# A change to a kernel

A Trainium2 kernel in raw Bass. Each change is traced through the code before it is run; then its result is given, and at the end why.

## The inputs

The reference program's inputs, by name, type and shape:

~~~text
x: float32 [6250, 256]
src: int32 [100000]
dst: int32 [100000]
edge_attr_64: float32 [100000, 64]
edge_type_6: int32 [100000]
edge_weight: float32 [100000]
node_type_3: int32 [6250]
L0_gnn_ln_g: float32 [256]
L0_gnn_ln_b: float32 [256]
L0_gnn_Wq: float32 [256, 256]
L0_gnn_bq: float32 [256]
L0_gnn_Wk: float32 [256, 256]
L0_gnn_bk: float32 [256]
L0_gnn_Wv: float32 [256, 256]
L0_gnn_bv: float32 [256]
L0_gnn_Wo: float32 [256, 256]
L0_gnn_bo: float32 [256]
L0_gnn_Wdk: float32 [256, 64]
L0_gnn_bdk: float32 [256]
L0_gnn_Wdv: float32 [256, 64]
L0_gnn_bdv: float32 [256]
L1_gnn_Wk: float32 [3, 256, 256]
L1_gnn_bk: float32 [3, 256]
L1_gnn_Wq: float32 [3, 256, 256]
L1_gnn_bq: float32 [3, 256]
L1_gnn_Wv: float32 [3, 256, 256]
L1_gnn_bv: float32 [3, 256]
L1_gnn_Wa: float32 [3, 256, 256]
L1_gnn_ba: float32 [3, 256]
L1_gnn_rel_pri: float32 [6, 4]
L1_gnn_rel_att: float32 [6, 4, 64, 64]
L1_gnn_rel_msg: float32 [6, 4, 64, 64]
L1_gnn_skip: float32 [3]
L1_gnn_ln_g: float32 [3, 256]
L1_gnn_ln_b: float32 [3, 256]
~~~

## The kernel

This version passes the check below. Parts that the changes do not touch are left out, as marked.

~~~python
from contextlib import ExitStack
import numpy as np
import concourse.bass as bass
from concourse import mybir
F32 = mybir.dt.float32
F32R = mybir.dt.float32r
BF16 = mybir.dt.bfloat16
I32 = mybir.dt.int32
ALU = mybir.AluOpType
ACT = mybir.ActivationFunctionType
AX = mybir.AxisListType.X
ds = bass.ds
P = 128
N, E, D, R = 6250, 100000, 256, 64
TYPES, RELS, HEADS = 3, 6, 4
DK = D // HEADS
HALF = D // P
EPS = 1e-5
CUTOFF = 5.0
SUB = 21
SEG = SUB * RELS
PER_GROUP = 6
# ... lines 23 to 27 left out
MINIS = E // MINI
# ... lines 29 to 31 left out
T0, T1 = 4, 3
CH0, CH1 = T0 * P, T1 * P
U = 8
BIG = 2.0 ** 100
FLOOR = -1e25
MIN_STEPS = 3
PARTS = 3
Q_ROW = PARTS * D + 2
SUB_ROWS, SUB_COLS = 100, 3
# ... lines 41 to 44 left out
    def slot(self, depth):
        return self.off % depth
# ... lines 47 to 57 left out
def wait(eng, sem, item, lag=0, per=1, extra=0):
    value = item.count(lag, per, extra)
    if not (isinstance(value, int) and value <= 0):
        eng.wait_ge(sem, value)
# ... lines 62 to 85 left out
def run_chunks(eng, steps, stages):
    most = max(lag for lag, _ in stages)
    for s in range(2 * U):
        for lag, f in stages:
            if s >= lag:
                f(Item(s // U, s % U - lag, U))
    with eng.Fori(2, steps) as i:
        for u in range(U):
            for lag, f in stages:
                f(Item(i, u - lag, U))
    for e in range(most):
        for lag, f in stages:
            if e < lag:
                f(Item(steps, e - lag, U))
def halves(ap):
    return ap.rearrange("(c p) n -> p c n", p=P)
def build(nc, x, rec, edge_feat_t, node_type, w0, out):
    with ExitStack() as top:
        def sem(name):
            return nc.alloc_semaphore(name=name)
        def sems(name, n):
            return [sem(f"{name}{k}") for k in range(n)]
        def keep(name, shape, dt=F32):
            return top.enter_context(nc.sbuf_tensor(name, shape, dt))
# ... lines 110 to 122 left out
        ident = keep("ident", [P, P])
        iota = keep("iota", [P, GROUP])
        eps, one, minus_big = keep("eps", [P, 1]), keep("one", [P, 1]), keep("minus_big", [P, 1])
# ... lines 126 to 129 left out
        before = nc.snapshot_sems()
# ... lines 131 to 135 left out
        c.update(w1=w1, w1_loaded=w1_loaded)
# ... lines 137 to 142 left out
def prepare(nc, c):
    sem = c["sem"]
    w0 = c["w0"]
    with ExitStack() as ctx:
        def sb(name, shape, dt=F32):
            return ctx.enter_context(nc.sbuf_tensor(name, shape, dt))
# ... lines 149 to 159 left out
        junk = sb("junk", [SUB_ROWS, MINIS])
# ... lines 161 to 173 left out
        with nc.Block() as block:
# ... lines 175 to 197 left out
            def _(act):
                act.wait_ge(clipped, 1)
                act.wait_ge(filled, 1)
                act.activation(cosine[:], clip[:], ACT.Sin, bias=half_pi[:],
                               scale=-float(np.pi) / CUTOFF).then_inc(cosine_ready, 1)
# ... lines 203 to 268 left out
def nodes_0(nc, c):
    sem, sems = c["sem"], c["sems"]
    w0 = c["w0"]
    UN = 4
    with ExitStack() as ctx:
        def sb(name, shape, dt=F32):
            return ctx.enter_context(nc.sbuf_tensor(name, shape, dt))
        def ps(name, shape):
            return ctx.enter_context(nc.psum_tensor(name, shape, F32))
# ... lines 278 to 311 left out
        held = sem("node0_held")
        with nc.Block() as block:
# ... lines 314 to 358 left out
            def _(act):
                act.wait_ge(w_loaded, 80)
                def root(a):
                    def f(it):
                        k = it.slot(4)
                        wait(act, mean_ready[a], it)
                        wait(act, shift_ready[a], it, 4)
                        act.activation(std[a][k][:], mv[a][k][:, 1:2], ACT.Sqrt,
                                       bias=c["eps"][0:GROUP, :]).then_inc(std_ready[a], 1)
                    return f
                def relu(it):
# ... lines 370 to 373 left out
                    act.activation(hs[k][:], xs[k][:], ACT.Relu, bias=shift[0][k][:],
                                   scale=rstd[0][k][:]).then_inc(h_ready, 1)
                def norm(it):
# ... lines 377 to 379 left out
                    act.activation(xn[k][:], hs[k][:], ACT.Identity, bias=shift[1][k][:],
                                   scale=rstd[1][k][:]).then_inc(xn_ready, 1)
                def affine(it):
# ... lines 383 to 385 left out
                    for j in range(HALF):
                        act.activation(xnT[k][:, j, :], xnT_p[k % 2][:, j, :], ACT.Identity, bias=beta_t[:, j:j + 1],
                                       scale=gamma_t[:, j:j + 1]).then_inc(xnT_ready, 1)
# ... lines 389 to 412 left out
                    def f(it):
                        k = it.slot(4)
                        if a == 0:
                            wait_slot(dve, x_loaded, it)
                        else:
                            wait(dve, h_ready, it)
                        dve.bn_stats(stat[a][k][:], src[k][:]).then_inc(stat_ready[a], 1)
                    return f
                def moments(a):
                    def f(it):
                        k = it.slot(4)
                        wait(dve, stat_ready[a], it)
                        dve.sem_inc(held, 1)
                        wait(dve, shift_ready[a], it, 4)
                        dve.sem_inc(held, 1)
                        dve.bn_aggr(mv[a][k][:], stat[a][k][:]).then_inc(mean_ready[a], 1)
                    return f
                def inverse(a):
                    def f(it):
                        k = it.slot(4)
                        wait(dve, std_ready[a], it)
                        wait(dve, h_ready if a == 0 else xn_ready, it, 4)
                        dve.reciprocal(rstd[a][k][:], std[a][k][:]).then_inc(rstd_ready[a], 1)
                    return f
                def offset(a):
                    def f(it):
                        k = it.slot(4)
                        wait(dve, rstd_ready[a], it)
                        dve.scalar_tensor_tensor(shift[a][k][:], mv[a][k][:, 0:1], -1.0, rstd[a][k][:],
                                                 ALU.mult, ALU.mult).then_inc(shift_ready[a], 1)
# ... lines 443 to 484 left out
def edges_0(nc, c):
    sem, sems = c["sem"], c["sems"]
    w0 = c["w0"]
    with ExitStack() as ctx:
        def sb(name, shape, dt=F32):
            return ctx.enter_context(nc.sbuf_tensor(name, shape, dt))
        def ps(name, shape):
            return ctx.enter_context(nc.psum_tensor(name, shape, F32))
# ... lines 493 to 506 left out
        hot = [sb(f"hot{k}", [P, T0, GROUP]) for k in range(4)]
        hotT = [sb(f"hotT{k}", [GROUP, T0, P], BF16) for k in range(2)]
# ... lines 509 to 516 left out
        qe_p = ps("qe_p", [P, T0, D])
        hotT_p = ps("hotT_p", [GROUP, T0, P])
        sum_p = ps("sum_p", [GROUP, 2, D])
# ... lines 520 to 523 left out
        local_ready, hot_ready = sem("local_ready"), sem("hot_ready")
        hotT_turned, hotT_ready = sem("hotT_turned"), sem("hotT_ready")
# ... lines 526 to 529 left out
        stored, held = sem("total_stored"), sem("edge0_held")
# ... lines 531 to 533 left out
        with nc.Block() as block:
            @block.sync
            def _(sp):
                sp.wait_ge(filled, 1)
                sp.dma_start(w_raw[0:R, :], w0["w_edge"]).then_inc(w_loaded, 16)
                for row in (R, LAST):
                    sp.dma_start(w_raw[row:row + 1, :], w0["b_edge"]).then_inc(w_loaded, 16)
                steps = chunk_steps(sp, c["steps0"])
# ... lines 542 to 546 left out
                def load(it):
# ... lines 548 to 557 left out
                    sp.sem_inc(held, 1)
# ... lines 559 to 575 left out
                def store(it):
# ... lines 577 to 579 left out
                    sp.sem_inc(held, 1)
                    wait(sp, stored, it, 1, per=16)
                    sp.sem_inc(held, 1)
                    sp.dma_start(c["agg_d"][ds(b * GROUP, GROUP), :], total[k][:]).then_inc(stored, 16)
                run_chunks(sp, steps, ((0, load), (5, store)))
                sp.wait_ge(stored, Item(steps, -1, U).count(per=16))
                sp.sem_inc(held, 1)
                sp.wait_ge(c["w1_loaded"], 16 * len(c["w1"]))
            @block.gpsimd
            def _(pool):
                steps = chunk_steps(pool, c["steps0"])
                def gather(it):
                    k = it.slot(U)
                    wait_slot(pool, loaded, it, LOADS)
                    pool.sem_inc(held, 1)
                    wait(pool, msg_ready, it, U)
                    pool.sem_inc(held, 1)
# ... lines 597 to 601 left out
                def split_rest(it):
                    k, s = it.slot(2), it.slot(U)
                    wait(pool, lead_ready, it, per=2)
                    pool.sem_inc(held, 1)
                    wait(pool, gates_summed, it, 2, per=T0)
                    pool.sem_inc(held, 1)
# ... lines 608 to 611 left out
            def _(act):
                steps = chunk_steps(act, c["steps0"])
                def split_lead(it):
                    k, s = it.slot(2), it.slot(U)
                    wait_slot(act, loaded, it, LOADS)
                    wait(act, gates_summed, it, 2, per=T0)
                    act.copy(parts[k][0:R, :], feat[s][:]).then_inc(lead_ready, 1)
                    act.copy(lead[k][0:R, :], feat[s][:]).then_inc(lead_ready, 1)
                def hot_out(it):
                    k = it.slot(2)
                    wait(act, hotT_turned, it)
                    wait(act, qe_ready, it, 2)
                    act.copy(hotT[k][:], hotT_p[:]).then_inc(hotT_ready, 1)
# ... lines 625 to 637 left out
            def _(dve):
# ... lines 639 to 654 left out
                steps = chunk_steps(dve, c["steps0"])
                def locate(it):
# ... lines 657 to 661 left out
                    wait(dve, hot_ready, it, 2)
                    dve.tensor_scalar(local[k][:], rec[s][:, :, 1], first_of(s), None,
                                      ALU.subtract).then_inc(local_ready, 1)
                def one_hot(it):
                    wait(dve, local_ready, it)
                    wait(dve, msg_summed, it, 4)
                    dve.tensor_tensor(hot[it.slot(4)][:],
                                      c["iota"][:].rearrange("p (o n) -> p o n", o=1).to_broadcast([P, T0, GROUP]),
                                      local[it.slot(2)][:].rearrange("p (t o) -> p t o", o=1).to_broadcast(
                                          [P, T0, GROUP]), ALU.is_equal).then_inc(hot_ready, 1)
                def q_times_k(it):
# ... lines 673 to 675 left out
                    dve.tensor_tensor(qk[k][:], qe_p[:], kv[s][:, :, 0:D], ALU.mult).then_inc(qk_ready, 1)
                def scores(it):
                    k = it.slot(2)
                    wait(dve, gates_ready, it, per=T0)
                    dve.sem_inc(held, 1)
                    wait(dve, qk_ready, it)
                    dve.sem_inc(held, 1)
# ... lines 683 to 686 left out
                def add_total(it):
                    k, s = it.slot(2), it.slot(U)
                    wait(dve, msg_summed, it)
                    wait(dve, stored, it, U, per=16)
                    wait(dve, total_ready, it, 1)
                    dve.scalar_tensor_tensor(total[s][:], total[it.prev().slot(U)][:], keep[s][:],
                                             sum_p[:, k, :], ALU.mult, ALU.add).then_inc(total_ready, 1)
                def weights(it):
# ... lines 695 to 708 left out
            def _(pe):
                pe.wait_ge(w_ready, 1)
                steps = chunk_steps(pe, c["steps0"])
                def turn(it):
                    wait(pe, hot_ready, it)
                    wait(pe, hotT_ready, it, 1)
                    for t in range(T0):
                        ins = pe.transpose(hotT_p[:, t, :], hot[it.slot(4)][:, t, :], c["ident"][:])
                    ins.then_inc(hotT_turned, 1)
# ... lines 718 to 726 left out
                def q_of_edges(it):
                    k, s = it.slot(2), it.slot(U)
                    wait(pe, hotT_ready, it)
# ... lines 730 to 744 left out
def nodes_1(nc, c):
    sem, sems = c["sem"], c["sems"]
    w0 = c["w0"]
    UN = 4
    KINDS = TYPES * HALF
    with ExitStack() as ctx:
        def sb(name, shape, dt=F32):
            return ctx.enter_context(nc.sbuf_tensor(name, shape, dt))
        def ps(name, shape):
            return ctx.enter_context(nc.psum_tensor(name, shape, F32))
# ... lines 755 to 761 left out
        bias = [sb(f"b_kvq{k}", [GROUP, 3 * D]) for k in range(4)]
# ... lines 763 to 800 left out
        held = sem("node1_held")
        LOADS = 4
        with nc.Block() as block:
            @block.sync
            def _(sp):
                def load(it):
# ... lines 807 to 809 left out
                    sp.sem_inc(held, 1)
                    wait(sp, kinds_ready, it, 4)
                    sp.sem_inc(held, 1)
# ... lines 813 to 842 left out
            def _(pool):
                def gather(it):
                    k = it.slot(4)
                    wait_slot(pool, loaded, it, LOADS)
                    pool.sem_inc(held, 1)
                    wait(pool, q_ready, it, 4)
                    pool.sem_inc(held, 1)
# ... lines 850 to 859 left out
            def _(act):
                act.copy(w_lead[:], w_raw[:]).then_inc(w_lead_ready, 1)
                act.wait_ge(scaled, RELS * HALF)
                act.copy(a_lead[:], a_raw[:]).then_inc(w_lead_ready, 1)
                def agg_out(it):
# ... lines 865 to 867 left out
                    act.copy(aggT[k][:], aggT_p).then_inc(aggT_ready, 1)
                def root(it):
# ... lines 870 to 872 left out
                    act.activation(std[k][:], mv[k][:, 1:2], ACT.Sqrt, bias=c["eps"][0:GROUP, :]).then_inc(std_ready, 1)
                def relu(it):
# ... lines 875 to 879 left out
                    act.activation(h1[k][:], x1[k][:], ACT.Relu, bias=shift[k][:], scale=rstd[k][:]).then_inc(h1_ready, 1)
                def h_lead(it):
# ... lines 882 to 884 left out
                    act.copy(hT_lead[k][:], hT[k][:]).then_inc(hT_lead_ready, 1)
                def q_lead(it):
# ... lines 887 to 889 left out
                    act.copy(qT_lead[k][:], qT_p).then_inc(qT_lead_ready, 1)
                def rel_first_part(it):
# ... lines 892 to 895 left out
                    for pair in range(PAIRS):
                        act.copy(qrel[k][:, 2 * pair:2 * pair + 2, 0, :], rel_p[pair][:]).then_inc(rel_first, 1)
                def rel_second_part(it):
                    k = it.slot(2)
                    wait(act, rel_left, it)
                    act.copy(qrel[k][:, :, 1, :], qrel_rest[k][:]).then_inc(rel_second, 1)
# ... lines 902 to 904 left out
            def _(dve):
# ... lines 906 to 921 left out
                def residual(it):
# ... lines 923 to 926 left out
                    dve.tensor_tensor(x1[k][:], agg_p[0:GROUP, 1, :], xh[k][:], ALU.add).then_inc(x1_ready, 1)
# ... lines 928 to 930 left out
                    dve.sem_inc(held, 1)
                    wait(dve, shift_ready, it, 4)
                    dve.sem_inc(held, 1)
                    dve.bn_aggr(mv[k][:], stat[k][:]).then_inc(mean_ready, 1)
                def scale(it):
# ... lines 936 to 956 left out
                def kvq_out(it):
# ... lines 958 to 962 left out
                    dve.tensor_tensor(kv[k][:], kv_p[:], bias[k][:, 0:2 * D], ALU.add).then_inc(kv_ready, 1)
                    wait(dve, q_summed, it)
                    wait(dve, qT_turned, it, 2)
                    dve.tensor_tensor(q[it.slot(2)][:], q_p[0:GROUP, 0, :], bias[k][:, 2 * D:3 * D],
                                      ALU.add).then_inc(q_ready, 1)
# ... lines 968 to 984 left out
            def _(pe):
# ... lines 986 to 1006 left out
                def project(it):
# ... lines 1008 to 1019 left out
                    sum_parts(kv_p[:], slice(0, 2 * D)).then_inc(kv_summed, 1)
                    wait(pe, qT_split, it, 1)
                    sum_parts(q_p[0:GROUP, 0, :], slice(2 * D, 3 * D)).then_inc(q_summed, 1)
                def turn_q(it):
                    wait(pe, q_ready, it)
                    for j in range(HALF):
                        ins = pe.transpose(qT_p[:, j, :], q[it.slot(2)][:, j * P:(j + 1) * P],
                                           c["ident"][0:GROUP, 0:GROUP])
                    ins.then_inc(qT_turned, 1)
                def relate(it):
# ... lines 1030 to 1032 left out
                    for pair in range(PAIRS):
                        rels = slice(2 * pair, 2 * pair + 2)
# ... lines 1035 to 1041 left out
                                        (7, relate)), UN)
def edges_1(nc, c):
    sem, sems = c["sem"], c["sems"]
    w0 = c["w0"]
    Q1_ROW = PARTS * D
    with ExitStack() as ctx:
        def sb(name, shape, dt=F32):
            return ctx.enter_context(nc.sbuf_tensor(name, shape, dt))
        def ps(name, shape, dt=F32):
# ... lines 1051 to 1069 stand in the diff
        peak_rest = [sb(f"peak_rest{k}", [SEG, HEADS]) for k in range(2)]
# ... lines 1071 to 1095 stand in the diff
        LOADS = 3
        with nc.Block() as block:
# ... lines 1098 to 1104 stand in the diff
                used = [sp.alloc_register(f"used1{k}") for k in range(U)]
                sp.reg_mov(blk, 0)
                sp.reg_mov(k_in, 0)
                def load(it):
                    k = it.slot(U)
                    b = sp.snap(blk, min_val=0, max_val=SUBS)
                    sp.reg_load((first, n), c["runs1"][0:1, ds(b, 1), :])
                    sp.reg_mul(at, k_in, CH1 // MINI)
                    sp.reg_add(at, at, first)
                    sp.reg_mul(at, at, MINI)
                    edge = sp.snap(at, min_val=0, max_val=EP - CH1)
# ... lines 1116 to 1119 left out
                    wait(sp, acc_ready, it, U)
                    sp.sem_inc(held, 1)
                    sp.dma_start(rec[k][:], c["rec_d"][ds(edge, CH1), :].rearrange("(p t) f -> p t f", t=T1)
                                 ).then_inc(loaded[k], 16)
                    sp.dma_start(qrel[k][:], c["qrel_d"][ds(sub * SEG, SEG), :]).then_inc(loaded[k], 16)
                    sp.dma_start(par[k][:], w0["par1"][ds(flag * P, P), ds(sub * 2, 2)]).then_inc(loaded[k], 16)
# ... lines 1126 to 1132 left out
                def store(it):
                    k = it.slot(U)
                    b = sp.snap(used[k], min_val=0, max_val=SUBS)
                    wait(sp, acc_ready, it)
                    sp.sem_inc(held, 1)
                    wait(sp, stored, it, 1, per=16)
                    sp.sem_inc(held, 1)
# ... lines 1140 to 1142 left out
                sp.wait_ge(stored, Item(steps, -1, U).count(per=16))
                sp.sem_inc(held, 1)
            @block.gpsimd
            def _(pool):
                pool.wait_ge(filled, U + 1)
                steps = chunk_steps(pool, c["steps1"])
                def gather(ts):
                    def f(it):
                        k = it.slot(U)
                        if ts[0] == 0:
                            wait_slot(pool, loaded, it, LOADS)
                            pool.sem_inc(held, 1)
                            wait(pool, wv_ready, it, U)
                            pool.sem_inc(held, 1)
                        for t in ts:
                            pool.indirect_dma_start(
                                kv[k][:, t, :], None, c["kv1_d"],
                                bass.IndirectOffsetOnAxis(ap=rec[k][:, t, 0:1].bitcast(I32), axis=0)
                            ).then_inc(gathered[k], 16)
                    return f
                def lead_part(j):
                    def f(it):
                        k = it.slot(2)
                        if j == 0:
                            hold(pool, held, score_ready, it.count())
                            wait(pool, partsT_turned, it, 2)
                            pool.sem_inc(held, 1)
                        else:
                            hold(pool, held, split_ready, it.count(1, 4, 2 * j))
                        src = score[it.slot(4)] if j == 0 else rest[k][j - 1]
                        pool.tensor_copy(parts[k][:, :, j, :], src[:]).then_inc(split_ready, 1)
                    return f
                def rest_part(j):
                    def f(it):
                        k = it.slot(2)
                        pool.wait_ge(split_ready, it.count(1, 4, 2 * j + 1))
                        src = score[it.slot(4)] if j == 0 else rest[k][j - 1]
                        if j == 0:
                            pool.tensor_tensor(rest[k][0][:], src[:], parts[k][:, :, j, :],
                                               ALU.subtract).then_inc(split_ready, 1)
                        else:
                            pool.tensor_tensor(parts[k][:, :, j + 1, :], src[:], parts[k][:, :, j, :],
                                               ALU.subtract).then_inc(split_ready, 1)
                    return f
                def fade_acc(it):
                    s, last = it.slot(U), it.prev().slot(U)
                    hold(pool, held, fade_ready, it.count())
                    wait(pool, acc_ready, it, 1)
                    pool.sem_inc(held, 1)
                    pool.tensor_tensor(faded[it.slot(2)][:], acc[last][:], fade[s][:].rearrange(
                        "s (h o) -> s h o", o=1).to_broadcast([SEG, HEADS, DK + 1]), ALU.mult).then_inc(faded_ready, 1)
                run_chunks(pool, steps, ((0, gather((0,))), (2, lead_part(0)), (2, rest_part(0)), (2, lead_part(1)),
                                         (2, rest_part(1)), (0, gather((1,))), (5, fade_acc), (0, gather((2,)))))
# ... lines 1196 to 1211 stand in the diff
                    wait(act, summed, it, 2)
                    act.activation(wv[k][:, :, :, DK], diff[k][:], ACT.Exp).then_inc(weight_ready, 1)
                    wait(act, drop_ready, it)
                    wait(act, faded_ready, it, U)
                    act.activation(fade[s][:], drop[s][:], ACT.Exp).then_inc(fade_ready, 1)
                def values(t):
                    def f(it):
                        k, s = it.slot(2), it.slot(U)
                        if t == 0:
                            wait(act, weight_ready, it)
                            wait_slot(act, gathered, it, T1)
                        for h in range(HEADS):
                            ins = act.activation(wv[k][:, t, h, 0:DK], kv[s][:, t, D + h * DK:D + (h + 1) * DK],
                                                 ACT.Copy, scale=wv[k][:, t, h, DK:DK + 1])
                        if t == T1 - 1:
                            ins.then_inc(wv_ready, 1)
                    return f
                def partsT_out(it):
# ... lines 1230 to 1236 stand in the diff
                for k in range(U):
                    dve.memset(peak[k][:], 0.0)
                    dve.memset(acc[k][:], 0.0).then_inc(filled, 1)
                dve.tensor_copy(identity[:], c["ident"][:]).then_inc(filled, 1)
                dve.wait_ge(filled, U + 1)
                steps = chunk_steps(dve, c["steps1"])
                def one_hot(it):
                    s = it.slot(U)
                    wait_slot(dve, loaded, it, LOADS)
                    wait(dve, summed, it, U)
                    dve.scalar_tensor_tensor(
                        hot[s][:], c["iota"][:].rearrange("p (o n) -> p o n", o=1).to_broadcast([P, T1, SEG]),
                        par[s][:, 0:1], rec[s][:, :, 2:3].to_broadcast([P, T1, SEG]),
                        ALU.add, ALU.is_equal).then_inc(hot_ready, 1)
                def q_times_k(it):
                    k, s = it.slot(2), it.slot(U)
                    wait(dve, qe_ready, it)
                    wait_slot(dve, gathered, it, T1)
                    wait(dve, score_ready, it, 2)
                    dve.tensor_tensor(qk[k][:].rearrange("p t h e -> p t (h e)"), qe_p[:, 0:T1, :], kv[s][:, :, 0:D],
                                      ALU.mult).then_inc(qk_ready, 1)
                def scores(it):
# ... lines 1259 to 1272 stand in the diff
                    wait(dve, peak_ready, it, 1)
                    dve.tensor_tensor(old[s][:], peak[it.prev().slot(U)][:],
                                      par[s][0:SEG, 1:2].to_broadcast([SEG, HEADS]), ALU.add).then_inc(old_ready, 1)
# ... lines 1276 to 1282 stand in the diff
                def peak_drop(it):
                    s = it.slot(U)
                    wait(dve, peak_ready, it)
                    wait(dve, fade_ready, it, U)
                    dve.tensor_tensor(drop[s][:], old[s][:], peak[s][:], ALU.subtract).then_inc(drop_ready, 1)
                def peak_part(j):
                    def f(it):
# ... lines 1290 to 1296 stand in the diff
                            dve.wait_ge(peak_split, it.count(1, 4, 1))
                            dve.tensor_tensor(peak_rest[k][:], peak[s][:], peak_parts[k][:, 0, :],
                                              ALU.subtract).then_inc(peak_split, 1)
                        elif j == 2:
                            dve.wait_ge(peak_split, it.count(1, 4, 2))
                            dve.tensor_scalar(peak_parts[k][:, 1, :], peak_rest[k][:], 1.0, None,
                                              ALU.mult).then_inc(peak_split, 1)
                        else:
                            dve.wait_ge(peak_split, it.count(1, 4, 3))
# ... lines 1306 to 1335 stand in the diff
                    wait(pe, qk_ready, it, 1)
                    for t in range(T1):
                        for j in range(PARTS):
                            ins = pe.matmul(qe_p[:, t, :], hotT[k][:, t * P:(t + 1) * P],
                                            qrel[s][:, j * D:(j + 1) * D], start=j == 0, stop=j == PARTS - 1)
                    ins.then_inc(qe_ready, 1)
                def turn_parts(it):
                    k = it.slot(2)
                    wait(pe, split_ready, it, per=4)
                    wait(pe, partsT_ready, it, 1)
                    for t in range(T1):
                        ins = pe.transpose(partsT_p[:, t * P:(t + 1) * P],
                                           parts[k][:, t].rearrange("p j h -> p (j h)"), identity[:])
# ... lines 1349 to 1385 stand in the diff
    w0 = c["w0"]
    UN = 8
    with ExitStack() as ctx:
        def sb(name, shape, dt=F32):
            return ctx.enter_context(nc.sbuf_tensor(name, shape, dt))
        def ps(name, shape):
            return ctx.enter_context(nc.psum_tensor(name, shape, F32))
        m_rel = sb("m_rel", [P, RELS, HALF, P])
# ... lines 1394 to 1398 left out
        acc = [sb(f"acc_in{k}", [SEG, PER_GROUP, HEADS, DK + 1]) for k in range(2)]
# ... lines 1400 to 1407 left out
        mass = [sb(f"mass_o{k}", [SEG, PER_GROUP, HEADS]) for k in range(2)]
        inv = [sb(f"inv{k}", [SEG, PER_GROUP, HEADS]) for k in range(2)]
# ... lines 1410 to 1435 left out
        spread_ready, count_summed, count_ready = sem("spread_o"), sem("count_summed"), sem("count_ready")
# ... lines 1437 to 1444 left out
        stored, held = sems("out_stored", UN), sem("out_held")
# ... lines 1446 to 1454 left out
        with nc.Block() as block:
            @block.sync
            def _(sp):
# ... lines 1458 to 1460 left out
                def load(it):
# ... lines 1462 to 1464 left out
                    sp.sem_inc(held, 1)
                    wait(sp, mean_pool, it, 2)
                    sp.sem_inc(held, 1)
# ... lines 1468 to 1485 left out
            def _(pool):
                def gather(it):
                    k = it.slot(UN)
                    wait_slot(pool, loaded, it, LOADS)
                    pool.sem_inc(held, 1)
                    wait(pool, affine_ready, it, UN)
                    pool.sem_inc(held, 1)
# ... lines 1493 to 1496 left out
                    pool.tensor_tensor(xh[k][:], x1[k][:], h1[k][:], ALU.add).then_inc(xh_ready, 1)
# ... lines 1498 to 1505 left out
                def means(it):
                    k = it.slot(2)
                    wait(pool, inv_ready, it)
                    wait(pool, meanT_turned, it, 2, per=PAIRS)
                    weigh(pool, k, slice(DVE_SUBS, PER_GROUP)).then_inc(mean_pool, 1)
                def affine(it):
# ... lines 1512 to 1515 left out
                    pool.tensor_tensor(normed[k][:], normed[k][:], beta_less[k][:], ALU.add).then_inc(affine_ready, 1)
                run_stages(pool, GROUPS, ((5, affine), (0, gather), (0, means), (2, less_h)), UN)
            @block.scalar
            def _(act):
# ... lines 1520 to 1530 left out
                def root(it):
# ... lines 1532 to 1534 left out
                    act.activation(std[k][:], mv[k][:, 1:2], ACT.Sqrt, bias=c["eps"][0:GROUP, :]).then_inc(std_ready, 1)
                def norm(it):
# ... lines 1537 to 1539 left out
                    act.activation(normed[k][:], mixed[k][:], ACT.Identity, bias=shift[k][:],
                                   scale=rstd[k][:]).then_inc(normed_ready, 1)
                run_stages(act, GROUPS, ((1, turn_out), (4, norm), (3, root)), UN)
            @block.vector
            def _(dve):
# ... lines 1545 to 1547 left out
                def kinds(it):
# ... lines 1549 to 1556 left out
                    dve.sem_inc(held, 1)
                    dve.tensor_tensor_reduce(row_kind[k][:], row_kind[k][:], gain[0:GROUP, :], 1.0, 0.0, ALU.mult,
                                             ALU.add, alpha[k][:]).then_inc(alpha_ready, 1)
                def inverses(it):
# ... lines 1561 to 1563 left out
                    dve.tensor_scalar(mass[k][:], acc[k][:, :, :, DK], 0.5, None, ALU.max).then_inc(mass_ready, 1)
                    wait(dve, count_summed, it, 2)
                    dve.tensor_scalar(here[k][:], acc[k][:, :, 0, DK], 0.5, None, ALU.is_gt).then_inc(here_ready, 1)
                def means(it):
# ... lines 1568 to 1572 left out
                    dve.tensor_tensor(spread[k][:], same_node[:].rearrange("s (o n) -> s o n", o=1).to_broadcast(
                        [SEG, PER_GROUP, SUB]), here[k][:].rearrange("s (j o) -> s j o", o=1).to_broadcast(
                        [SEG, PER_GROUP, SUB]), ALU.mult).then_inc(spread_ready, 1)
                    wait(dve, inv_ready, it)
                    wait(dve, meanT_turned, it, 2, per=PAIRS)
                    weigh(dve, k, slice(0, DVE_SUBS)).then_inc(mean_ready, 1)
# ... lines 1579 to 1605 left out
                def transform(it):
# ... lines 1607 to 1610 left out
                    dve.scalar_tensor_tensor(trans[k][:], trans_p[:], per_rel[k][:], ba_less[k][:],
                                             ALU.mult, ALU.add).then_inc(trans_ready, 1)
                def mix(it):
# ... lines 1614 to 1616 left out
                    dve.scalar_tensor_tensor(mixed[k][:], trans[k][:], alpha[k][:], h1[k][:],
                                             ALU.mult, ALU.add).then_inc(mixed_ready, 1)
# ... lines 1619 to 1622 left out
                def variance(it):
                    k = it.slot(UN)
                    wait(dve, stat_ready, it)
                    dve.sem_inc(held, 1)
                    wait(dve, shift_ready, it, UN)
                    dve.sem_inc(held, 1)
                    dve.bn_aggr(mv[k][:], stat[k][:]).then_inc(var_ready, 1)
                def scale(it):
# ... lines 1631 to 1639 left out
                def finish(it):
# ... lines 1641 to 1645 left out
                    dve.scalar_tensor_tensor(res[k][:], normed[k][:], count[k][:, 1:2], xh[k][:],
                                             ALU.mult, ALU.add).then_inc(res_ready, 1)
# ... lines 1648 to 1651 left out
            def _(pe):
                pe.wait_ge(w_loaded, 16 * WEIGHTS)
                pe.wait_ge(filled, 1)
                def turn(it):
                    k = it.slot(2)
                    wait(pe, spread_ready, it)
# ... lines 1658 to 1662 left out
                    for pair in range(PAIRS):
                        if pair == 0:
                            wait(pe, meanT_act, it, 1, per=2)
# ... lines 1666 to 1675 left out
                def relate(it):
                    k = it.slot(2)
                    wait(pe, meanT_act, it, per=2)
# ... lines 1679 to 1695 left out
def device_arrays(a):
    def f(name):
        return np.ascontiguousarray(a[name])
# ... lines 1699 to 1718 left out
    spread_head = np.zeros((PARTS, HEADS, HEADS, SEG), np.float32)
    for h in range(HEADS):
        spread_head[:, h, h, :] = 1.0
    return {
        "x": padded(f("x"), NP),
        "rec": rec,
        "edge_feat_t": np.ascontiguousarray(padded(f("edge_attr_64"), EP).T),
        "node_type": padded(f("node_type_3").astype(np.int32, copy=False), NP)[None, :],
        "w_qkv": np.concatenate([f("L0_gnn_Wq").T, f("L0_gnn_Wk").T, f("L0_gnn_Wv").T], 1),
        "b_qkv": np.concatenate([f("L0_gnn_bq"), f("L0_gnn_bk"), f("L0_gnn_bv")])[None, :],
        "b_o": f("L0_gnn_bo")[None, :],
        "gamma_t": np.ascontiguousarray(f("L0_gnn_ln_g").reshape(HALF, P).T),
        "beta_t": np.ascontiguousarray(f("L0_gnn_ln_b").reshape(HALF, P).T),
        "w_edge": np.concatenate([f("L0_gnn_Wdk").T, f("L0_gnn_Wdv").T], 1),
        "b_edge": np.concatenate([f("L0_gnn_bdk"), f("L0_gnn_bdv")])[None, :],
        "ident": np.eye(P, dtype=np.float32),
        "iota": np.arange(GROUP, dtype=np.float32)[None, :],
        "begin": np.ascontiguousarray((SUB * np.arange(SUBS, dtype=np.float32)).reshape(SUB_COLS, SUB_ROWS).T),
        "w_o": f("L0_gnn_Wo").T,
        "w_kvq1": np.concatenate([f("L1_gnn_Wk"), f("L1_gnn_Wv"), f("L1_gnn_Wq")], 2).reshape(TYPES * D, 3 * D),
        "b_kvq1": np.concatenate([f("L1_gnn_bk"), f("L1_gnn_bv"), f("L1_gnn_bq")], 1),
        "a_rel": a_rel,
        "m_rel": m_rel,
        "prior": prior,
        "par1": par1.reshape(2 * P, 2 * SUBS),
        "spread_head": spread_head.reshape(PARTS * HEADS, HEADS, SEG).astype(mybir.dt.np(BF16)),
# ... lines 1745 to 1751 stand in the diff
    import concourse.bacc as bacc
    from concourse.bass_utils import run_bass_kernel_spmd
    nc = bacc.Bacc("TRN2", target_bir_lowering=False, num_devices=1)
    arrays, aps = {}, {}
    for name, v in device_arrays(inputs).items():
        v = np.ascontiguousarray(v)
        arrays["in_" + name] = v
        aps[name] = nc.dram_tensor("in_" + name, v.shape, mybir.dt.from_np(v.dtype), kind="ExternalInput").ap()
# ... lines 1760 to 1763 left out
~~~

## The check

Each version is built for the chip and then run in the instruction-level simulator with its race detector on. The run must end, and the outputs must be finite and agree with the reference within bounds. A version can fail by a data race, a semaphore race, a deadlock, NaN or inf, wrong values, a read of memory that it has not written, or a refusal by the build. The simulator fills memory that was never written with NaN and refuses most reads of bytes that still belong to an earlier tile. The race detector takes semaphore waits and drains, with what follows from them, as order. Queue order serves between TensorE's matmuls and transposes, except in the row-tile case below; on another engine it does not order a compute instruction's write after an earlier compute instruction's read, whatever the distance. It also counts as data races, when nothing orders them, two engines on one PSUM bank and 32-partition quadrant, reads included; two matmuls from different row tiles of one tiling mode into one bank and quadrant; and two Pool instructions in which different Q7 cores both read or both write the same 16 partitions, the cores being counted from each operand's start partition. A wait on an engine's compute instruction covers its earlier compute instructions. Most reads of SBUF or PSUM bytes last written under another tensor's name are refused, padding included.

## Change 1, to the kernel above

~~~diff
--- before.py
+++ after.py
@@ -1051,19 +1051,19 @@
             return ctx.enter_context(nc.psum_tensor(name, shape, dt))
         spread_head = sb("spread_head", [HEADS * PARTS, HEADS, SEG], BF16)
         identity = sb("ident_bf16", [P, P], BF16)
-        mask_diag = sb("mask_diag", [P, P], BF16)
         rec = [sb(f"rec1{k}", [P, T1, 4]) for k in range(U)]
         qrel = [sb(f"qrel1{k}", [SEG, Q1_ROW], BF16) for k in range(U)]
         par = [sb(f"par1{k}", [P, 2]) for k in range(U)]
         kv = [sb(f"kv1c{k}", [P, T1, 2 * D]) for k in range(U)]
         hot = [sb(f"hot1{k}", [P, T1, SEG]) for k in range(U)]
-        cold = [sb(f"cold1{k}", [P, T1, SEG], BF16) for k in range(4)]
+        mask = [sb(f"mask{k}", [SEG, CH1]) for k in range(4)]
         hotT = [sb(f"hotT1{k}", [SEG, CH1], BF16) for k in range(4)]
         qk = [sb(f"qk1{k}", [P, T1, HEADS, DK]) for k in range(2)]
         score = [sb(f"score{k}", [P, T1, HEADS]) for k in range(4)]
         rest = [[sb(f"score_rest{k}{j}", [P, T1, HEADS]) for j in range(PARTS - 1)] for k in range(2)]
         parts = [sb(f"score_parts{k}", [P, T1, PARTS, HEADS], BF16) for k in range(2)]
         partsT = [sb(f"score_partsT{k}", [PARTS * HEADS, CH1], BF16) for k in range(2)]
+        junk = [sb(f"masked_scores{k}", [SEG, HEADS, CH1]) for k in range(2)]
         top = [sb(f"top{k}", [SEG, HEADS]) for k in range(U)]
         old = [sb(f"old{k}", [SEG, HEADS]) for k in range(U)]
         peak = [sb(f"peak{k}", [SEG, HEADS]) for k in range(U)]
@@ -1071,25 +1071,28 @@
         peak_parts = [sb(f"peak_parts{k}", [SEG, PARTS, HEADS], BF16) for k in range(2)]
         drop = [sb(f"drop{k}", [SEG, HEADS]) for k in range(U)]
         fade = [sb(f"fade{k}", [SEG, HEADS]) for k in range(U)]
+        of_edge = [sb(f"of_edge{k}", [P, T1, HEADS]) for k in range(2)]
         diff = [sb(f"diff{k}", [P, T1, HEADS]) for k in range(2)]
         wv = [sb(f"wv{k}", [P, T1, HEADS, DK + 1]) for k in range(2)]
         faded = [sb(f"faded{k}", [SEG, HEADS, DK + 1]) for k in range(2)]
         acc = [sb(f"acc{k}", [SEG, HEADS, DK + 1]) for k in range(U)]
         qe_p = ps("qe1_p", [P, 4, D])
-        score_p = ps("score_p", [SEG, T1, HEADS, P])
-        turned_p = ps("turned_p", [P, 1024], BF16)
-        partsT_p, coldT_p = turned_p[0:PARTS * HEADS, 0:CH1], turned_p[0:SEG, 512:512 + CH1]
-        peak_p = ps("peak_p", [P, T1, HEADS])
-        sum_p = ps("sum1_p", [SEG, HEADS, DK + 1])
+        score_p = ps("score_p", [SEG, HEADS, 512])
+        hotT_p = ps("hotT1_p", [SEG, CH1])
+        small_p = ps("small_p", [P, 512])
+        SUM_COLS = HEADS * (DK + 1)
+        sum_p = small_p[0:SEG, 0:SUM_COLS].rearrange("s (h e) -> s h e", h=HEADS)
+        peak_p = small_p[:, SUM_COLS:SUM_COLS + T1 * PARTS * HEADS].rearrange("p (t j) -> p t j", t=T1)
+        partsT_p = small_p[0:PARTS * HEADS, 512 - CH1 // 2:512].bitcast(BF16)
         const_loaded, filled = sem("edge1_consts"), sem("edge1_filled")
         loaded, gathered = sems("edge1_loaded", U), sems("kv1_gathered", U)
-        hot_ready, cold_ready, coldT_turned, hotT_ready = sem("hot1"), sem("cold1"), sem("coldT1"), sem("hotT1")
+        hot_ready, hotT_turned, hotT_ready, mask_ready = sem("hot1"), sem("hotT1_turned"), sem("hotT1"), sem("mask1")
         qe_ready, qk_ready, score_ready = sem("qe1"), sem("qk1"), sem("score1")
         split_ready = sem("score_split")
         partsT_turned, partsT_ready, spread_ready = sem("partsT_turned"), sem("partsT_ready"), sem("score_spread")
         top_ready, old_ready, peak_ready, drop_ready = sem("top_ready"), sem("old_ready"), sem("peak_ready"), sem("drop_ready")
         peak_split = sem("peak_split")
-        of_edge_ready, diff_ready = sem("peak_of_edge"), sem("diff_ready")
+        spread_back, of_edge_ready, diff_ready = sem("peak_spread_back"), sem("peak_of_edge"), sem("diff_ready")
         weight_ready, fade_ready, wv_ready = sem("weight1"), sem("fade_ready"), sem("wv_ready")
         summed, faded_ready, acc_ready = sem("wv_summed"), sem("faded_ready"), sem("acc_ready")
         stored, held = sem("acc_stored"), sem("edge1_held")
@@ -1098,7 +1101,6 @@
             @block.sync
             def _(sp):
                 sp.dma_start(spread_head[:], w0["spread_head"]).then_inc(const_loaded, 16)
-                sp.dma_start(mask_diag[:], w0["mask_diag"]).then_inc(const_loaded, 16)
                 steps = chunk_steps(sp, c["steps1"])
                 blk, k_in, first, n, at, row, later, done = (sp.alloc_register(name + "1") for name in (
                     "blk", "k_in", "first", "n", "at", "row", "later", "done"))
@@ -1196,16 +1198,14 @@
             @block.scalar
             def _(act):
                 steps = chunk_steps(act, c["steps1"])
-                def colds(it):
-                    wait(act, hot_ready, it)
-                    wait(act, spread_ready, it, 4)
-                    act.activation(cold[it.slot(4)][:], hot[it.slot(U)][:], ACT.Identity, bias=c["one"][:],
-                                   scale=-1.0).then_inc(cold_ready, 1)
                 def transposed_hot(it):
-                    wait(act, coldT_turned, it)
-                    wait(act, of_edge_ready, it, 4)
-                    act.activation(hotT[it.slot(4)][:], coldT_p, ACT.Identity, bias=c["one"][0:SEG, :],
-                                   scale=-1.0).then_inc(hotT_ready, 1)
+                    wait(act, hotT_turned, it)
+                    wait(act, spread_back, it, 4)
+                    act.copy(hotT[it.slot(4)][:], hotT_p[:]).then_inc(hotT_ready, 1)
+                def masks(it):
+                    wait(act, top_ready, it, 4, per=HEADS)
+                    act.activation(mask[it.slot(4)][:], hotT_p[:], ACT.Identity, bias=c["minus_big"][0:SEG, :],
+                                   scale=BIG).then_inc(mask_ready, 1)
                 def weights(it):
                     k, s = it.slot(2), it.slot(U)
                     wait(act, diff_ready, it)
@@ -1230,7 +1230,7 @@
                     wait(act, partsT_turned, it)
                     wait(act, spread_ready, it, 2)
                     act.copy(partsT[it.slot(2)][:], partsT_p).then_inc(partsT_ready, 1)
-                run_chunks(act, steps, ((4, weights), (0, colds), (4, values(0)), (1, transposed_hot), (4, values(1)),
+                run_chunks(act, steps, ((4, weights), (1, transposed_hot), (4, values(0)), (1, masks), (4, values(1)),
                                         (2, partsT_out), (4, values(2))))
             @block.vector
             def _(dve):
@@ -1259,14 +1259,21 @@
                     wait(dve, qk_ready, it)
                     wait(dve, diff_ready, it, 4)
                     dve.tensor_reduce(score[it.slot(4)][:], qk[it.slot(2)][:], AX, ALU.add).then_inc(score_ready, 1)
-                def maxima(it):
-                    s = it.slot(U)
-                    wait(dve, spread_ready, it)
-                    dve.sem_inc(held, 1)
-                    wait(dve, peak_ready, it, U)
-                    dve.sem_inc(held, 1)
-                    dve.tensor_reduce(top[s][:], score_p[:].rearrange("s t h e -> s h t e"),
-                                      mybir.AxisListType.XY, ALU.max).then_inc(top_ready, 1)
+                def maxima(h):
+                    def f(it):
+                        k, s = it.slot(2), it.slot(U)
+                        if h == 0:
+                            wait(dve, spread_ready, it)
+                            dve.sem_inc(held, 1)
+                            wait(dve, mask_ready, it)
+                            dve.sem_inc(held, 1)
+                            wait(dve, top_ready, it, 2, per=HEADS)
+                            dve.sem_inc(held, 1)
+                            wait(dve, peak_ready, it, U)
+                            dve.sem_inc(held, 1)
+                        dve.tensor_tensor_reduce(junk[k][:, h, :], score_p[:, h, 0:CH1], mask[it.slot(4)][:], 1.0, -BIG,
+                                                 ALU.add, ALU.max, top[s][:, h:h + 1]).then_inc(top_ready, 1)
+                    return f
                 def old_peak(it):
                     s = it.slot(U)
                     wait(dve, drop_ready, it, U)
@@ -1276,7 +1283,7 @@
                 def new_peak(it):
                     s = it.slot(U)
                     wait(dve, old_ready, it)
-                    wait(dve, top_ready, it)
+                    wait(dve, top_ready, it, per=HEADS)
                     wait(dve, peak_split, it, U, per=4)
                     dve.scalar_tensor_tensor(peak[s][:], top[s][:], FLOOR, old[s][:], ALU.max,
                                              ALU.max).then_inc(peak_ready, 1)
@@ -1290,7 +1297,7 @@
                         k, s = it.slot(2), it.slot(U)
                         if j == 0:
                             wait(dve, peak_ready, it)
-                            wait(dve, of_edge_ready, it, 2)
+                            wait(dve, spread_back, it, 2)
                             dve.tensor_scalar(peak_parts[k][:, 0, :], peak[s][:], 1.0, None,
                                               ALU.mult).then_inc(peak_split, 1)
                         elif j == 1:
@@ -1306,30 +1313,36 @@
                             dve.tensor_tensor(peak_parts[k][:, 2, :], peak_rest[k][:], peak_parts[k][:, 1, :],
                                               ALU.subtract).then_inc(peak_split, 1)
                     return f
+                def peak_back(it):
+                    wait(dve, spread_back, it)
+                    wait(dve, diff_ready, it, 2)
+                    dve.tensor_reduce(of_edge[it.slot(2)][:], peak_p.rearrange("p t (j h) -> p t h j", j=PARTS),
+                                      AX, ALU.add).then_inc(of_edge_ready, 1)
                 def below_peak(it):
                     wait(dve, of_edge_ready, it)
                     wait(dve, weight_ready, it, 2)
-                    dve.tensor_tensor(diff[it.slot(2)][:], score[it.slot(4)][:], peak_p[:],
+                    dve.tensor_tensor(diff[it.slot(2)][:], score[it.slot(4)][:], of_edge[it.slot(2)][:],
                                       ALU.subtract).then_inc(diff_ready, 1)
                 def add_acc(it):
                     wait(dve, summed, it)
                     wait(dve, faded_ready, it)
                     wait(dve, stored, it, U, per=16)
-                    dve.tensor_tensor(acc[it.slot(U)][:], faded[it.slot(2)][:], sum_p[:], ALU.add).then_inc(acc_ready, 1)
-                run_chunks(dve, steps, ((2, q_times_k), (4, below_peak), (2, scores), (3, old_peak), (0, one_hot),
-                                        (3, maxima), (5, add_acc), (3, new_peak), (3, peak_drop), (3, peak_part(0)),
+                    dve.tensor_tensor(acc[it.slot(U)][:], faded[it.slot(2)][:], sum_p, ALU.add).then_inc(acc_ready, 1)
+                run_chunks(dve, steps, ((4, peak_back), (2, q_times_k), (4, below_peak), (2, scores), (3, old_peak),
+                                        (0, one_hot), (3, maxima(0)), (3, maxima(1)), (3, maxima(2)), (3, maxima(3)),
+                                        (5, add_acc), (3, new_peak), (3, peak_drop), (3, peak_part(0)),
                                         (3, peak_part(1)), (3, peak_part(2)), (3, peak_part(3))))
             @block.tensor
             def _(pe):
-                pe.wait_ge(const_loaded, 32)
+                pe.wait_ge(const_loaded, 16)
                 pe.wait_ge(filled, U + 1)
                 steps = chunk_steps(pe, c["steps1"])
-                def turn_cold(it):
-                    wait(pe, cold_ready, it)
-                    wait(pe, hotT_ready, it, 1)
+                def turn_hot(it):
+                    wait(pe, hot_ready, it)
+                    wait(pe, mask_ready, it, 1)
                     for t in range(T1):
-                        ins = pe.transpose(coldT_p[:, t * P:(t + 1) * P], cold[it.slot(4)][:, t, :], identity[:])
-                    ins.then_inc(coldT_turned, 1)
+                        ins = pe.transpose(hotT_p[:, t * P:(t + 1) * P], hot[it.slot(U)][:, t, :], c["ident"][:])
+                    ins.then_inc(hotT_turned, 1)
                 def q_of_edges(it):
                     k, s = it.slot(4), it.slot(U)
                     wait(pe, hotT_ready, it)
@@ -1349,37 +1362,29 @@
                     ins.then_inc(partsT_turned, 1)
                 def spread(it):
                     k = it.slot(2)
-                    wait(pe, cold_ready, it)
-                    wait(pe, top_ready, it, 1)
-                    for t in range(T1):
-                        pe.matmul(score_p[:, t], cold[it.slot(4)][:, t, :],
-                                  mask_diag[:].rearrange("p (o e) -> p o e", o=1).to_broadcast([P, HEADS, P]),
-                                  start=True, stop=False)
                     wait(pe, partsT_ready, it)
-                    for t in range(T1):
-                        for h in range(HEADS):
-                            ins = pe.matmul(score_p[:, t, h, :], spread_head[:, h, :], partsT[k][:, t * P:(t + 1) * P],
-                                            start=False, stop=h == HEADS - 1)
+                    wait(pe, top_ready, it, 1, per=HEADS)
+                    for h in range(HEADS):
+                        ins = pe.matmul(score_p[:, h, 0:CH1], spread_head[:, h, :], partsT[k][:], start=True, stop=True)
                     ins.then_inc(spread_ready, 1)
                 def peaks_of_edges(it):
                     k = it.slot(4)
                     wait(pe, peak_split, it, per=4)
-                    wait(pe, diff_ready, it, 1)
+                    wait(pe, of_edge_ready, it, 1)
                     for t in range(T1):
-                        for j in range(PARTS):
-                            ins = pe.matmul(peak_p[:, t, :], hotT[k][:, t * P:(t + 1) * P],
-                                            peak_parts[it.slot(2)][:, j, :], start=j == 0, stop=j == PARTS - 1)
-                    ins.then_inc(of_edge_ready, 1)
+                        ins = pe.matmul(peak_p[:, t, :], hotT[k][:, t * P:(t + 1) * P],
+                                        peak_parts[it.slot(2)][:].rearrange("s j h -> s (j h)"), start=True, stop=True)
+                    ins.then_inc(spread_back, 1)
                 def sum_values(it):
                     k, s = it.slot(2), it.slot(U)
                     wait(pe, wv_ready, it)
                     wait(pe, hot_ready, it)
                     wait(pe, acc_ready, it, 1)
                     for t in range(T1):
-                        ins = pe.matmul(sum_p[:], hot[s][:, t, :], wv[k][:, t].rearrange("p h e -> p (h e)"),
+                        ins = pe.matmul(sum_p, hot[s][:, t, :], wv[k][:, t].rearrange("p h e -> p (h e)"),
                                         start=t == 0, stop=t == T1 - 1)
                     ins.then_inc(summed, 1)
-                run_chunks(pe, steps, ((5, sum_values), (1, turn_cold), (1, q_of_edges), (2, turn_parts),
+                run_chunks(pe, steps, ((5, sum_values), (1, turn_hot), (1, q_of_edges), (2, turn_parts),
                                        (3, peaks_of_edges), (2, spread)))
 def nodes_out(nc, c):
     sem, sems = c["sem"], c["sems"]
@@ -1745,7 +1750,6 @@
         "w_a": f("L1_gnn_Wa").reshape(TYPES * D, D),
         "typed": np.concatenate([f("L1_gnn_ba"), f("L1_gnn_ln_g"), f("L1_gnn_ln_b")], 1),
         "skip": f("L1_gnn_skip")[None, :],
-        "mask_diag": (-BIG * np.eye(P, dtype=np.float32)).astype(mybir.dt.np(BF16)),
         "same_node": (np.arange(SEG)[:, None] // RELS == np.arange(SUB)).astype(np.float32),
     }
 def kernel(**inputs):
~~~

### Trace

1. The hunks in order.
- SBUF: `mask_diag` and `cold` go; `mask` [SEG, CH1] x4, `junk` [SEG, HEADS, CH1] x2 and `of_edge` [P, T1, HEADS] x2 come.
- PSUM: `score_p` becomes [SEG, HEADS, 512]; `hotT_p` is new; `sum_p`, `peak_p` and `partsT_p` become views of one `small_p` [P, 512].
- Semaphores: `cold_ready` and `coldT_turned` go; `hotT_turned`, `mask_ready` and `spread_back` come.
- SP: one constant load fewer; PE waits `const_loaded` 16.
- ACT: `colds` goes; `transposed_hot` and `masks` both read `hotT_p`; new stage order.
- DVE: `maxima(h)` per head with `tensor_tensor_reduce`; `top_ready` counts `per=HEADS`; new `peak_back`; `below_peak` reads `of_edge`.
- PE: `turn_hot` transposes fp32 `hot`; `spread` is four single matmuls; `peaks_of_edges` is one matmul per t and raises `spread_back`.
- Host: the `mask_diag` array goes.

2. Constants. SEG = 21 x 6 = 126, CH1 = 3 x 128 = 384, DK = 256 // 4 = 64, SUM_COLS = 4 x 65 = 260, T1 x PARTS x HEADS = 36.

3. PSUM space. `qe_p` is 4 x 256 x 4 = 4096 bytes, two banks. `score_p` is 4 x 512 x 4 = 8192 bytes, four banks. `hotT_p` is 1536 bytes and `small_p` 2048 bytes. The byte total is 15872 of 16384; rounded to banks it is 2 + 4 + 1 + 1 = 8 of 8. It fits. With bank-aligned starts, each head of `score_p` has one bank and its matmul writes 384 columns, under 512.

4. SBUF growth per partition: `junk` 2 x 4 x 384 x 4 = 12288, `mask` 4 x 1536 = 6144, `of_edge` 96; removed are `cold` 4 x 756 = 3024 and `mask_diag` 256. The net is about 15 KiB. Beside `junk`, the largest printed users are `kv` 8 x 6144 = 49152, `qrel` 8 x 1536 = 12288 and `hot` 8 x 1512 = 12096, so the printed sum stays near 105 KiB. Some of the `keep` tensors are left out, so no full total can be formed.

5. Layout of `small_p`. `sum_p` is columns 0 to 260 on partitions 0 to 125. `peak_p` is columns 260 to 296 on partitions 0 to 127. `partsT_p` is columns 320 to 512 on partitions 0 to 11, 192 fp32 words or 384 bf16 = CH1. The bytes are disjoint, but all three lie in one 2 KiB bank and all three cover quadrant 0. Before the change they were three separate tensors. The Trainium skill, page "PSUM — Partial Sum Buffer", states that two engines on one bank and quadrant collide even at disjoint columns, reads against reads included.

6. Accumulation in that bank. Does a `start=True` break an open group? The only group of several matmuls is `sum_values`, t = 0, 1, 2, issued back to back. The same page says matmuls start and complete in program order, and that a first matmul clears bits, not data. Nothing from `turn_parts` or `peaks_of_edges` falls inside that group, so the values hold.

7. Users of the bank. PE writes in `sum_values` (lag 5), `turn_parts` (lag 2), `peaks_of_edges` (lag 3). ACT reads in `partsT_out` (lag 2). DVE reads in `peak_back` (lag 4) and `add_acc` (lag 5). At step s PE handles items s-5, s-2 and s-3 there.

8. ACT `partsT_out(n)` against PE `peaks_of_edges(n-1)`, both at step n+2. ACT waits `partsT_turned` for n, then reads `partsT_p`. On PE, `peaks_of_edges(n-1)` follows `turn_parts(n)` directly. Its waits are `wait(pe, peak_split, it, per=4)` for n-1 and `wait(pe, of_edge_ready, it, 1)` for n-2.
- Does either follow from the ACT copy of n? `peak_split(n-1)` follows `peak_ready(n-1)`, `top_ready(n-1)`, `spread_ready(n-1)` and `partsT_ready(n-1)`. It also follows `mask_ready(n-1)`, raised at ACT step n, and earlier DVE waits at step n+2 such as `weight_ready` for n-4. None reaches ACT step n+2, position six.
- The first PE wait on `partsT_ready` for n is in `spread(n)`, which stands after `peaks_of_edges(n-1)` in the tuple.
- The other direction: ACT's waits are `partsT_turned(n)`, raised before that matmul, and `spread_ready(n-2)`, raised two steps earlier.

9. The trips. Step 2: `turn_parts(0)`, then `spread(0)`; no peaks yet, and `spread(0)` waits for the copy. Step 3: `turn_parts(1)` raises `partsT_turned` to 2; ACT copies `partsT_p`; PE runs `peaks_of_edges(0)` after `peak_split` reaches 4, while the `of_edge_ready` wait has a count of at most 0 and is skipped. `peak_split` 4 follows only `partsT_ready` 1. The PE write to columns 260 to 296 and the ACT read of columns 320 to 512 on partitions 0 to 11 have no order either way. A middle step, 10, pairs `partsT_out(8)` with `peaks_of_edges(7)` in the same way, and so does the last item. This is a bank and quadrant conflict between two engines.

10. A second pair. DVE `peak_back(0)` at step 4 waits `spread_back` 1 and reads `peak_p`. PE `turn_parts(2)` at step 4 waits `split_ready` 12, which follows `scores(2)` on DVE step 4, after `peak_back(0)`; a wait on `score_ready` covers the earlier DVE instruction, so this pair is ordered. `add_acc(0)` at DVE step 5 reads `sum_p` after `summed` 1, while PE goes on to `turn_parts(3)`, which waits on `scores(3)`, issued before `add_acc(0)`. Nothing orders that write against the read: another conflict, two steps later.

11. `hotT_p`. `turn_hot(n+1)` waits `mask_ready` for n; `masks(n)` follows `transposed_hot(n)` on ACT, and a wait on an instruction covers the earlier ones, so both reads are done. `masks` has no `hotT_turned` wait, but `transposed_hot` of the same item passed it earlier in the step. Overwrite of `mask` is held by `wait(act, top_ready, it, 4, per=HEADS)`, and of `hotT` by `spread_back` lag 4, which also covers `q_of_edges`. Both PE operands are fp32.

12. `score_p`, `junk`, `of_edge`. `spread(n)` waits all four `top_ready` of n-1; `maxima(0)` waits `spread_ready`, `mask_ready` and `top_ready` lag 2. The reduce has one PSUM input. `of_edge` is written by `peak_back` before `below_peak`, ordered by `of_edge_ready`, and reuse waits `diff_ready` lag 2. `hot` reuse waits `summed` lag U, which covers `turn_hot`. The line that fills `minus_big` is left out.

13. Deadlock. At step s, DVE `maxima(s-3)` needs `spread(s-3)` from PE step s-1, which follows `peaks_of_edges(s-4)`, which needs DVE step s-1 and `peak_back(s-5)` of step s-1. `peak_back(s-4)` needs PE step s-1. ACT `masks(s-1)` needs `top_ready(s-5)` from DVE step s-2. Each of these chains leads back to an earlier step, so they form no cycle.

14. Weighing. Space fits, the arithmetic holds and no cycle appears. The conflict of step 9 is a missing order on every schedule and is met at pipeline step 3 of `edges_1`, before the one of step 10. The forecast is a data race on the bank of `small_p`.

Verdict before the run: it fails with a data race (chance of passing: 4 in 100).

### Result

The version failed with a data race.

~~~text
PsumBankConflict: PSUM bank conflict (core 0): Activation READ(small_p) and the earlier PE WRITE(small_p) both use PSUM bank 7, partitions 0-31, and nothing orders them: the earlier instruction is PE instruction #9497 and engine Activation is only synchronized with PE instructions through #9494.
Prior Instruction I-14523 :  PE Matmult out=[dt.float32@small_p_set+284:[[512, 128], [1, 12]]] in=[dt.bfloat16@peak_parts0_set:[[12, 126], [1, 12]], dt.bfloat16@hotT10_set+256:[[384, 126], [1, 128]]] start_tensor_calc=True stop_tensor_calc=True tile_size=(128, 128) tile_position=(0, 0)  update:S[peak_spread_back]++1
Current Instruction I-12305 : ACT TensorCopy wait:S[partsT_turned]>=2 out=[dt.bfloat16@score_partsT1_set:[[384, 12], [1, 384]]] in=[dt.bfloat16@small_p_set+640:[[1024, 12], [1, 384]]]  update:S[partsT_ready]++1
~~~

## Trying a fix

Steps 8 and 9 name it: PE I-14523 is the t = 2 matmul of `peaks_of_edges(0)`, at 260 + 24 = 284; ACT I-12305 is `partsT_out(1)`, waiting `partsT_turned` 2, at bf16 offset 640, column 320. Every pair sharing bank 7 needs an order, step 10's included.

~~~diff
--- before.py
+++ after.py
@@ -1316,4 +1316,5 @@
                 def peak_back(it):
                     wait(dve, spread_back, it)
+                    wait(dve, summed, it, 1)
                     wait(dve, diff_ready, it, 2)
                     dve.tensor_reduce(of_edge[it.slot(2)][:], peak_p.rearrange("p t (j h) -> p t h j", j=PARTS),
@@ -1357,4 +1358,5 @@
                     wait(pe, split_ready, it, per=4)
                     wait(pe, partsT_ready, it, 1)
+                    wait(pe, acc_ready, it, 3)
                     for t in range(T1):
                         ins = pe.transpose(partsT_p[:, t * P:(t + 1) * P],
@@ -1386,5 +1388,5 @@
                     ins.then_inc(summed, 1)
                 run_chunks(pe, steps, ((5, sum_values), (1, turn_hot), (1, q_of_edges), (2, turn_parts),
-                                       (3, peaks_of_edges), (2, spread)))
+                                       (2, spread), (3, peaks_of_edges)))
 def nodes_out(nc, c):
     sem, sems = c["sem"], c["sems"]
~~~

Moving `spread` first puts ACT's copy before `peaks_of_edges`. `acc_ready` lag 3 puts `add_acc(s-5)` before `turn_parts(s-2)`, and so before ACT's read. `summed` lag 1 puts `sum_values(s-5)` before `peak_back(s-4)`, a pair the trace missed. The new waits risk a deadlock, yet each needs only work reachable without its waiter, in the last steps too. No space is added. Left-out lines and faults that the race hid are the remaining risk. Chance of passing: 85 in 100.

The patched version passed the check.

The run confirms that the three edits together order `small_p` for the detector without a deadlock; no chip ran it. The patch cures the fault. No run tested `acc_ready` lag 3 or `summed` lag 1 alone; the code calls for both. It gives up overlap between `peaks_of_edges` and ACT's copy, `turn_parts` and `add_acc`, and `sum_values` and `peak_back`. The printed lines show no further place to mend.

## Why change 1 failed

The deciding rule is in the check and in the Trainium skill, "PSUM — Partial Sum Buffer": two engines on one bank and quadrant collide even at disjoint columns. Before the change `peak_p`, `sum_p` and `turned_p` were separate tensors; rounded to banks as in step 3, each has its own bank, and that version passed the check with its waits. A chip would be harmed where the accesses overlap (not run): by that page, `PSUM_COLLISION`, status 1004 and wrong data read.

The trace in hindsight. Steps 5, 8 and 9 decided it. Step 10 ordered `peak_back` against `turn_parts` but left out `sum_values`, which can write the bank during that read at the same pipeline step. Its own conflict, `add_acc` against `turn_parts`, was not run alone; the patched version orders both pairs. One figure is false: step 4, "the printed sum stays near 105 KiB"; the printed tensors of `edges_1` add to 122512 bytes per partition, about 120 KiB, since `wv`, `faded` and `acc` alone add 16640. The build accepted the space, and bank 7 agrees with the count in step 3. Step 4 lacked some of the `keep` tensors and step 12 the fill of `minus_big`; both said so, and the patched version, which keeps both, passed.

To carry over. When a change packs several PSUM tensors into one bank as views, list every engine that touches that bank and quadrant and find an order for each cross-engine pair across pipeline lags, direct or through other waits; waits written per buffer can leave a pair that spans two buffers unordered.
